# A change to a kernel

A Trainium2 kernel in raw Bass. Each change is traced through the code before it is run; then its result is given, and at the end why.

## The inputs

From the reference program:

~~~python
kernel_name = 'mk_adaln_ffn_d1_seqx_r4_ea4fd5'
_drawn_inputs = setup_inputs
def setup_inputs(seed: int=0):
    np.random.seed(seed)
    _w = jnp.asarray
    def _rec_inputs():
        import jax
        import jax.numpy as jnp
        _rk = jax.random.key(seed)
        x = -0.000125 + 0.9999 * jax.random.normal(jax.random.fold_in(_rk, 1), (32, 64, 1024), jnp.float32)
        _lenS = 64 - jax.random.randint(jax.random.fold_in(_rk, 7), (32,), 0, max(1, 64 // 4) + 1, jnp.int32)
        _lenS2 = 64 - jax.random.randint(jax.random.fold_in(_rk, 8), (32,), 0, max(1, 64 // 4) + 1, jnp.int32)
        itok_B_0_7 = jax.random.randint(jax.random.fold_in(_rk, 11), (32,), 0, 8, jnp.int32)
        return (x, itok_B_0_7)
    x, itok_B_0_7 = _rec_inputs()
    def _L0_cond_setup():
        import jax, jax.numpy as jnp
        import numpy as np
        TOP_K = 2
        LANG_BIAS = 5.0
        SCALING = 32.0 / 16.0
        LANGUAGE_PAD_ID = -1
        key = jax.random.key(seed)
        ks = jax.random.split(key, 6)
        B, T, D, O, E, R = (4, 512, 1024, 1024, 8, 16)
        x = jax.random.normal(ks[0], (B, T, D), dtype=jnp.float32)
        language_ids = jax.random.randint(ks[1], (B,), 0, E).astype(jnp.int64)
        W = jax.random.normal(ks[2], (O, D), dtype=jnp.float32) * (1.0 / np.sqrt(D))
        Wr = jax.random.normal(ks[3], (E, D), dtype=jnp.float32) * (1.0 / np.sqrt(D))
        A = jax.random.normal(ks[4], (E, R, D), dtype=jnp.float32) * (1.0 / np.sqrt(D))
        Bm = jax.random.normal(ks[5], (O, R), dtype=jnp.float32) * 0.0
        Bm = jnp.broadcast_to(Bm, (E, O, R)) + jax.random.normal(ks[5], (E, O, R), dtype=jnp.float32) * 0.02
        return {'x': x, 'language_ids': language_ids, 'W': W, 'Wr': Wr, 'A': A, 'B': Bm}
    _L0_cond_all = _L0_cond_setup()
    _L0_cond_in = {k: v for k, v in _L0_cond_all.items() if k in ('W', 'Wr', 'A', 'B')}
    del _L0_cond_all
    def _L0_ffn_setup():
        import jax, jax.numpy as jnp
        import numpy as np
        OUT, IN, RANK = (1024, 1024, 256)
        B, T = (4, 1024)
        key = jax.random.key(seed)
        kx, ku, ks, kv = jax.random.split(key, 4)
        x = jax.random.normal(kx, (B, T, IN), dtype=jnp.float32)
        U = jax.random.normal(ku, (OUT, RANK), dtype=jnp.float32) / np.sqrt(OUT)
        S = jax.random.uniform(ks, (RANK,), dtype=jnp.float32, minval=0.1, maxval=10.0)
        S = jnp.sort(S)[::-1]
        V = jax.random.normal(kv, (IN, RANK), dtype=jnp.float32) / np.sqrt(IN)
        return {'x': x, 'U': U, 'S': S, 'V': V}
    _L0_ffn_all = _L0_ffn_setup()
    _L0_ffn_in = {k: v for k, v in _L0_ffn_all.items() if k in ('U', 'S', 'V')}
    del _L0_ffn_all
    return {'x': x, 'itok_B_0_7': itok_B_0_7, 'L0_cond_W': _L0_cond_in['W'], 'L0_cond_Wr': _L0_cond_in['Wr'], 'L0_cond_A': _L0_cond_in['A'], 'L0_cond_B': _L0_cond_in['B'], 'L0_ffn_U': _L0_ffn_in['U'], 'L0_ffn_S': _L0_ffn_in['S'], 'L0_ffn_V': _L0_ffn_in['V']}
def setup_inputs(seed=0):
    import zlib
    import numpy as np
    out = dict(_drawn_inputs(seed))
    spreads = {}
    factors = {'L0_cond_Wr': 4.052}
    for name, (base, spread) in spreads.items():
        noise = np.random.default_rng([zlib.crc32(name.encode()), seed]).standard_normal(out[name].shape)
        drawn = base * np.exp(spread * noise) if base else spread * noise
        out[name] = jnp.asarray(drawn.astype(out[name].dtype))
    for name, factor in factors.items():
        out[name] = (out[name] * factor).astype(out[name].dtype)
    return out
~~~

## The kernel

This version passes the check below. Parts that the changes do not touch are left out, as marked.

~~~python
from contextlib import ExitStack
import concourse.bass as bass
from concourse import mybir
F32 = mybir.dt.float32
F32R = mybir.dt.float32r
I32 = mybir.dt.int32
U32 = mybir.dt.uint32
ALU = mybir.AluOpType
ACT = mybir.ActivationFunctionType
LANG_BIAS = 5.0
SCALING = 32.0 / 16.0
def adaln_ffn(nc, xt, x, ids, VW, W, AW, B, U, S, out):
    P = 128
    TILES, _, DC, _ = xt.shape
    D = DC * P
    E = 8
    ER = AW.shape[2] - E
    R = ER // E
    OC, _, HQ = W.shape
    O = OC * P
    RANK = U.shape[1] * P
    MC = RANK // P
    BANK = 512
    HALF = D // BANK
    CPB = BANK // P
    LOG = ER
    Z0 = ER + E
    COLS = ER + E + RANK
# ... lines 29 to 31 left out
    XR = 6
    GATE_STEPS = 7
    FINS = 4
    assert ER == P and O == D and DC == 2 * MH and RANK * 2 == BANK and COLS <= BANK
    x_v = x.rearrange("(g p) d -> g p d", p=P)
    out_v = out.rearrange("b t d -> (b t) d").rearrange("(g p) d -> g p d", p=P)
    with ExitStack() as ctx:
        def sb(name, shape, dt):
            return ctx.enter_context(nc.sbuf_tensor(name, shape, dt))
        def bank(name):
            return ctx.enter_context(nc.psum_tensor(name, [P, BANK], F32))
        def sem(name):
            return ctx.enter_context(nc.semaphore(name))
        x_all = sb("x_all", [P, XR, D], F32)
        xt_raw = sb("xt_raw", [P, XTR, DC, P], F32)
        xT_hi = sb("xT_hi", [P, 2, DC, P], F32R)
        xT_lo = sb("xT_lo", [P, 2, DC, P], F32R)
        vw_raw = sb("vw_raw", [P, OC, RANK + HQ], F32)
# ... lines 50 to 52 left out
        v_hi = sb("v_hi", [P, OC, RANK], F32R)
        v_lo = sb("v_lo", [P, OC, RANK], F32R)
        aw_raw = sb("aw_raw", [P, DC, ER + E], F32)
        b_raw = sb("b_raw", [P, OC, ER], F32)
        b_hi = sb("b_hi", [P, OC, ER], F32R)
        b_lo = sb("b_lo", [P, OC, ER], F32R)
        proj_hi = sb("proj_hi", [P, DC, COLS], F32R)
        proj_lo = sb("proj_lo", [P, DC, COLS], F32R)
        u_raw = sb("u_raw", [P, MC, O], F32)
        us_hi = sb("us_hi", [P, MC, O], F32R)
        us_lo = sb("us_lo", [P, MC, O], F32R)
        s_col = sb("s_col", [P, MC], F32)
        bv_hi = sb("bv_hi", [P, RANK], F32R)
        bv_lo = sb("bv_lo", [P, RANK], F32R)
        ident = sb("ident", [P, P], F32)
        zeros = sb("zeros", [P, P], F32R)
        ids_i = sb("ids_i", [P, TILES], I32)
        ids_f = sb("ids_f", [P, TILES], F32)
        iota_e = sb("iota_e", [P, E], F32)
        target = sb("target", [P, TILES, E], F32)
        logit = sb("logit", [P, E], F32)
# ... lines 74 to 78 left out
        rsum = sb("rsum", [P, 1], F32)
        chosen = sb("chosen", [P, 2, E], F32)
        pick = sb("pick", [P, 2, E], F32)
        gate = sb("gate", [P, E], F32)
        gh = sb("gh", [P, ER], F32)
        ghT_hi = sb("ghT_hi", [P, P], F32R)
        ghT_lo = sb("ghT_lo", [P, P], F32R)
        z_sb = sb("z_sb", [P, RANK], F32)
        zs = sb("zs", [P, 5, P], F32)
        zh = w_hi[:, :, :].rearrange("p c n -> p (c n)")[:, 0:2 * 7 * P].rearrange("p (q j n) -> p q j n", q=2, j=7)
        zl = w_lo[:, :, :].rearrange("p c n -> p (c n)")[:, 0:2 * 7 * P].rearrange("p (q j n) -> p q j n", q=2, j=7)
        y = vw_raw[:, :, :].rearrange("p c n -> p (c n)")[:, 0:MC * O].rearrange("p (m o) -> p m o", m=MC)
        tsum = vw_raw[:, :, :].rearrange("p c n -> p (c n)")[:, MC * O:2 * MC * O].rearrange("p (j n) -> p j n", n=BANK)
        ups = vw_raw[:, :, :].rearrange("p c n -> p (c n)")[:, 2 * MC * O:2 * MC * O + 3 * BANK].rearrange(
            "p (j n) -> p j n", n=BANK)
        th = v_hi[:, :, :].rearrange("p c n -> p (c n)").rearrange("p (j n) -> p j n", n=BANK)
        tl = v_lo[:, :, :].rearrange("p c n -> p (c n)").rearrange("p (j n) -> p j n", n=BANK)
        pj = [bank("pj0"), bank("pj1")]
        fin = [bank(f"fin{n}") for n in range(FINS)]
        gt = bank("gt")
        zt = bank("zt")
        bv_ps = zt[:, RANK:2 * RANK]
# ... lines 101 to 109 left out
        x_load = [sem(f"x_load{j}") for j in range(XR)]
        stored = [sem(f"stored{j}") for j in range(XR)]
# ... lines 112 to 126 left out
        us_lo_done = sem("us_lo_done")
# ... lines 128 to 141 left out
        z_copied = sem("z_copied")
        zt_done = sem("zt_done")
        x22_copied = sem("x22_copied")
        sums_done = sem("sums_done")
        za_hi = sem("za_hi")
        za_lo = sem("za_lo")
        zb_hi = sem("zb_hi")
        zb_lo = sem("zb_lo")
        y_done = sem("y_done")
        tsum_done = sem("tsum_done")
        th_done = sem("th_done")
        tl_done = sem("tl_done")
        prod = sem("prod")
        u_copied = sem("u_copied")
        fin_read = sem("fin_read")
        side_add = sem("side_add")
        end_prod = sem("end_prod")
# ... lines 159 to 171 stand in the diff
        @block.sync
        def _(sp):
            def load_w(k):
                sp.dma_start(w_raw[:, k, :], W[k, :, :]).then_inc(w_load[k], 16)
            def load_xt(t):
                if t >= XTR:
                    sp.wait_ge(xt_lo, t - XTR + 1)
                sp.dma_start(xt_raw[:, t % XTR, :, :], xt[t, :, :, :]).then_inc(xt_load[t % XTR], 16)
            def load_x(t):
# ... lines 181 to 190 stand in the diff
            for k in (1, *range(3, OC)):
                sp.dma_start(vw_raw[:, k, :], VW[k, :, :]).then_inc(vw_load[k], 16)
            sp.dma_start(ids_i[:, :], ids).then_inc(ids_load, 16)
            load_w(0)
            load_w(1)
            sp.dma_start(aw_raw[:, :, :], AW).then_inc(aw_load, 16)
            load_xt(0)
            load_w(2)
            load_w(3)
            sp.dma_start(b_raw[:, :, :], B).then_inc(b_load, 16)
            for k in range(4, OC):
                load_w(k)
            load_xt(1)
            sp.dma_start(s_col[:, :], S).then_inc(s_load, 16)
            sp.dma_start(u_raw[:, :, :], U).then_inc(u_load, 16)
            for t in range(2, XTR):
                load_xt(t)
            for t in range(XR):
                load_x(t)
            for s in range(TILES):
                if s + XTR < TILES:
                    load_xt(s + XTR)
# ... lines 213 to 225 stand in the diff
                sp.wait_ge(stored[j], 16 * n)
        @block.gpsimd
        def _(pool):
            nc.gpsimd.memset(zeros[:, :].bitcast(F32), 0.0).then_inc(const, 1)
            nc.gpsimd.memset(ident[:, :], 0.0).then_inc(const, 1)
            pool.wait_ge(const, 2)
            nc.gpsimd.affine_select(out=ident[:, :], in_=ident[:, :], compare_op=ALU.not_equal, fill=1.0,
                                    base=0, pattern=[[-1, P]], channel_multiplier=1).then_inc(const, 1)
            for e in range(E):
                nc.gpsimd.memset(iota_e[:, e:e + 1], float(e)).then_inc(const, 1)
            def split_x(t):
                pool.wait_ge(xt_hi, t + 1)
                nc.gpsimd.tensor_sub(xT_lo[:, t % 2, :, :], xt_raw[:, t % XTR, :, :],
                                     xT_hi[:, t % 2, :, :].bitcast(F32)).then_inc(xt_lo, 1)
            def make_tsum():
                pool.wait_ge(y_done, 2)
                nc.gpsimd.tensor_sub(tsum[:, 0, :], y[:, 0, BANK:], y[:, 0, 0:BANK]).then_inc(tsum_done, 1)
                nc.gpsimd.tensor_sub(tsum[:, 2, :], y[:, 1, BANK:], y[:, 0, BANK:]).then_inc(tsum_done, 1)
                pool.wait_ge(tsum_done, 1)
                nc.gpsimd.tensor_sub(tsum[:, 1, :], y[:, 1, BANK:], tsum[:, 0, :]).then_inc(tsum_done, 1)
                pool.wait_ge(tsum_done, 3)
                nc.gpsimd.tensor_sub(tsum[:, 3, :], y[:, 1, 0:BANK], tsum[:, 1, :]).then_inc(tsum_done, 1)
            def side(t, n, j):
# ... lines 249 to 266 stand in the diff
        @block.tensor
        def _(pe):
            def triple(dst, l_hi, l_lo, r_hi, r_lo, first, last, shared=False):
                nc.tensor.matmul(dst, l_hi, r_hi, start=first, stop=False, skip_group_check=shared)
                nc.tensor.matmul(dst, l_hi, r_lo, start=False, stop=False, skip_group_check=shared)
                return nc.tensor.matmul(dst, l_lo, r_hi, start=False, stop=last, skip_group_check=shared)
            def p_dst(h, m):
                j = MH * h + m
                return fin[j // 2][:, RANK * (j % 2):RANK * (j % 2 + 1)]
            def p_first():
# ... lines 277 to 294 left out
                last.then_inc(w_used, 1)
            def p_chunk(i):
                h, k = divmod(i, OC)
                pe.wait_ge(w_lo_done, i + 1)
                if h == 0:
                    pe.wait_ge(v_lo_done, k + 1)
                for m in range(MH):
                    cols = slice(m * P, (m + 1) * P)
                    last = triple(p_dst(h, m), w_hi[:, i % WRING, cols], w_lo[:, i % WRING, cols],
                                  v_hi[:, k, :], v_lo[:, k, :], False, True, shared=True)
# ... lines 305 to 326 stand in the diff
                last.then_inc(zt_done, 1)
            def product(p, dst, x, y_hi, y_lo, first, last):
                q = p % 2
                triple(dst[:, :], zh[:, q, x, :], zl[:, q, x, :], y_hi, y_lo, first, last, shared=True).then_inc(prod, 1)
            def us(m, n):
                cols = slice(n * BANK, (n + 1) * BANK)
# ... lines 333 to 368 stand in the diff
                p7(p)
                p5(p)
                p2(p)
# ... lines 372 to 379 stand in the diff
                last.then_inc(end_prod, 1)
            def make_bv():
                pe.wait_ge(b_lo_done, 1)
                for c in range(OC):
# ... lines 384 to 392 stand in the diff
                        pe.wait_ge(aw_lo, 1)
                        pe.wait_ge(p_lo, 2)
                    if s == 0 and k in (MH, MH + 2):
                        pe.wait_ge(p_lo, k // 2 + 1)
# ... lines 397 to 414 stand in the diff
            for n in range(6):
                nc.tensor.matmul(fin[n % FINS][:, :].rearrange("p (c n) -> p c n", c=CPB), zeros[:, :],
                                 zero_row, start=True, stop=True)
            p_first()
            for i in range(1, 2 * OC):
                p_chunk(i)
# ... lines 421 to 431 stand in the diff
            p5(p)
            transpose_gh(LAST)
            p2(p)
            p4(p)
            mix(LAST)
# ... lines 437 to 453 stand in the diff
                h, k = divmod(i, OC)
                if i == 0:
                    nc.scalar.copy(w_hi[:, 0, 0:P], w_chunk(0)[:, 0:P]).then_inc(w_hi_done, 1)
                    act.wait_ge(vw_rest_load, 16)
                    nc.scalar.copy(w_hi[:, 0, P:HQ], w_chunk(0)[:, P:HQ]).then_inc(w_hi_done, 1)
                    return
                if i >= OC:
                    act.wait_ge(w_load[i - OC], 16)
                if i >= WRING:
                    act.wait_ge(w_used, i - WRING + 1)
                nc.scalar.copy(w_hi[:, i % WRING, :], w_chunk(i)).then_inc(w_hi_done, 1)
            def split_v(k):
                act.wait_ge(vw_load[k], 16)
                nc.scalar.copy(v_hi[:, k, :], vw_raw[:, k, 0:RANK]).then_inc(v_hi_done, 1)
            def split_p(b):
                act.wait_ge(w_used, OC if b < 2 else 2 * OC)
                nc.scalar.copy(proj_hi[:, 2 * b:2 * b + 2, Z0:COLS],
                               fin[b][:, :].rearrange("p (c n) -> p c n", c=2)).then_inc(p_hi, 1)
            def split_x(t):
                act.wait_ge(xt_load[t % XTR], 16 * (t // XTR + 1))
                if t >= 2:
                    act.wait_ge(pj_done, t - 1)
                nc.scalar.copy(xT_hi[:, t % 2, :, :], xt_raw[:, t % XTR, :, :]).then_inc(xt_hi, 1)
            def scale_u(m):
                nc.scalar.activation(us_hi[:, m, :], u_raw[:, m, :], ACT.Copy,
                                     scale=s_col[:, m:m + 1]).then_inc(us_hi_done, 1)
            def make_y(m):
                nc.scalar.activation(y[:, m, :], u_raw[:, m, :], ACT.Copy, scale=s_col[:, m:m + 1]).then_inc(y_done, 1)
# ... lines 482 to 532 stand in the diff
            act.wait_ge(const, 3 + E)
            nc.scalar.activation(esum[:, :], iota_e[:, 0:1], ACT.Exp).then_inc(act_warm, 1)
            act.wait_ge(act_warm, 1)
            for i in range(2 * OC):
                if i < OC:
                    split_v(i)
                split_w(i)
                if i == OC + 1:
                    act.wait_ge(aw_load, 16)
                    nc.scalar.copy(proj_hi[:, :, 0:Z0], aw_raw[:, :, :]).then_inc(aw_hi, 1)
# ... lines 543 to 545 left out
                if i == OC + 4:
                    split_x(0)
                if i == OC + 6:
                    act.wait_ge(b_load, 16)
                    nc.scalar.copy(b_hi[:, :, :], b_raw[:, :, :]).then_inc(b_hi_done, 1)
            split_p(2)
            split_p(3)
            split_x(1)
            exp_top(0)
            act.wait_ge(s_load, 16)
            act.wait_ge(u_load, 16)
            scale_u(0)
# ... lines 558 to 569 stand in the diff
                dve.wait_ge(w_hi_done, i + 2)
                nc.vector.tensor_sub(w_lo[:, i % WRING, :], w_chunk(i),
                                     w_hi[:, i % WRING, :].bitcast(F32)).then_inc(w_lo_done, 1)
            def split_v(k):
                dve.wait_ge(v_hi_done, k + 1)
                nc.vector.tensor_sub(v_lo[:, k, :], vw_raw[:, k, 0:RANK], v_hi[:, k, :].bitcast(F32)).then_inc(v_lo_done, 1)
            def split_p(b):
                dve.wait_ge(p_hi, b + 1)
                nc.vector.tensor_sub(proj_lo[:, 2 * b:2 * b + 2, Z0:COLS],
                                     fin[b][:, :].rearrange("p (c n) -> p c n", c=2),
                                     proj_hi[:, 2 * b:2 * b + 2, Z0:COLS].bitcast(F32)).then_inc(p_lo, 1)
            def scale_u(m):
                dve.wait_ge(us_hi_done, m + 1)
                nc.vector.scalar_tensor_tensor(us_lo[:, m, :], u_raw[:, m, :], s_col[:, m:m + 1],
                                               us_hi[:, m, :].bitcast(F32), ALU.mult, ALU.subtract).then_inc(us_lo_done, 1)
            def make_target():
                dve.wait_ge(ids_load, 16)
                dve.wait_ge(const, 3 + E)
                nc.vector.tensor_copy(ids_f[:, :], ids_i[:, :]).then_inc(setup, 1)
                dve.wait_ge(setup, 1)
                nc.vector.tensor_tensor(
                    target[:, :, :],
                    ids_f[:, :].rearrange("p (t o) -> p t o", o=1).to_broadcast([P, TILES, E]),
# ... lines 593 to 601 stand in the diff
                nc.vector.drain()
                nc.vector.tensor_scalar(dtop[:, :], top[:, 0:2], top[:, 0:1], None, ALU.subtract).then_inc(dtop_ready, 1)
                nc.vector.max_index(top_i[:, :], top[:, :], logit[:, :]).then_inc(gate_step, 1)
                dve.wait_ge(gate_step, n + 3)
                nc.vector.tensor_tensor(chosen[:, :, :],
                                        iota_e[:, :].rearrange("p (o e) -> p o e", o=1).to_broadcast([P, 2, E]),
# ... lines 608 to 613 stand in the diff
                dve.wait_ge(gate_step, n + 4)
                nc.vector.tensor_tensor(pick[:, :, :], chosen[:, :, :],
                                        etop[:, :].rearrange("p (j o) -> p j o", o=1).to_broadcast([P, 2, E]),
                                        ALU.mult).then_inc(gate_step, 1)
                dve.wait_ge(gate_step, n + 6)
# ... lines 619 to 625 stand in the diff
                dve.wait_ge(gt_hi, t + 1)
                nc.vector.tensor_sub(ghT_lo[:, :], gt[:, 0:P], ghT_hi[:, :].bitcast(F32)).then_inc(gt_lo, 1)
            def split_t(b):
# ... lines 629 to 642 stand in the diff
                dve.wait_ge(sums_done, n + 2)
                nc.vector.tensor_sub(zs[:, 3, :], zs[:, 0, :], zs[:, 2, :]).then_inc(sums_done, 1)
                nc.vector.tensor_sub(zs[:, 4, :], zt[:, P:RANK], zs[:, 2, :]).then_inc(sums_done, 1)
            def split_zb(p):
                dve.wait_ge(zb_hi, p + 1)
                nc.vector.tensor_sub(zl[:, p % 2, 2:7, :], zs[:, :, :],
# ... lines 649 to 705 stand in the diff
                split_w(i)
                if i == OC:
                    make_target()
                if i == OC + 1:
                    dve.wait_ge(aw_hi, 1)
                    nc.vector.tensor_sub(proj_lo[:, :, 0:Z0], aw_raw[:, :, :],
                                         proj_hi[:, :, 0:Z0].bitcast(F32)).then_inc(aw_lo, 1)
                if i == OC + 3:
                    split_p(0)
# ... lines 715 to 724 left out
            scale_u(0)
            dve.wait_ge(bv_hi_done, 1)
            nc.vector.scalar_tensor_tensor(bv_lo[:, :], bv_ps, SCALING, bv_hi[:, :].bitcast(F32),
                                           ALU.mult, ALU.subtract).then_inc(bv_lo_done, 1)
            split_gh(0)
            scale_u(1)
            gates_top(1)
            gates_apply(1)
            split_za(0)
# ... lines 734 to 756 stand in the diff
    from concourse.bass_utils import run_bass_kernel_spmd
    P = 128
    x = np.ascontiguousarray(inputs["x"])
    NB, SEQ, D = x.shape
    TILES, DC = NB * SEQ // P, D // P
    A, Wr, B, U, S, V = (np.asarray(inputs[n]) for n in
                         ("L0_cond_A", "L0_cond_Wr", "L0_cond_B", "L0_ffn_U", "L0_ffn_S", "L0_ffn_V"))
    E, R, _ = A.shape
    O, RANK = V.shape
    OC = O // P
    W = np.asarray(inputs["L0_cond_W"]).reshape(P, OC, D)
    x2 = x.reshape(NB * SEQ, D)
    laid = {
        "xt": x2.reshape(TILES, P, DC, P).transpose(0, 3, 2, 1),
        "x": x2,
        "ids": np.repeat(np.asarray(inputs["itok_B_0_7"]), SEQ).reshape(TILES, P).T,
        "VW": np.concatenate([V.reshape(P, OC, RANK), W[:, :, :D // 2]], axis=2).transpose(1, 0, 2),
        "W": W[:, :, D // 2:].transpose(1, 0, 2),
        "AW": np.concatenate([A.reshape(E * R, D).T, Wr.T], axis=1).reshape(DC, P, E * R + E).transpose(1, 0, 2),
        "B": B.reshape(E, P, O // P, R).transpose(1, 2, 0, 3).reshape(P, O // P, E * R),
        "U": U.reshape(O, RANK // P, P).transpose(2, 1, 0),
        "S": S.reshape(RANK // P, P).T,
# ... lines 779 to 789 left out
~~~

## The check

Each version is built for the chip and then run in the instruction-level simulator with its race detector on. The run must end, and the outputs must be finite and agree with the reference within bounds. A version can fail by a data race, a semaphore race, a deadlock, NaN or inf, wrong values, a read of memory that it has not written, or a refusal by the build. The simulator fills memory that was never written with NaN and refuses most reads of bytes that still belong to an earlier tile.

## Change 1, to the kernel above

~~~diff
--- before.py
+++ after.py
@@ -159,13 +159,12 @@
         end_read = sem("end_read")
         LAST = TILES - 1
         PAIRS = TILES // 2
-        SP_PAIRS = PAIRS - 1
+        FAST = PAIRS - 2
+        HEAD_PRODS = 2 * HALF
         PRODS = 7
         READS = 6
         ADDS = 3
         bank_a, bank_b, bank_c, bank_d = fin
-        def pj_bank(t):
-            return bank_c if t == 2 else pj[t % 2]
         def w_chunk(i):
             return vw_raw[:, i, RANK:RANK + HQ] if i < OC else w_raw[:, i - OC, :]
         block = ctx.enter_context(nc.Block())
@@ -181,10 +180,13 @@
                 if t >= XR:
                     sp.wait_ge(stored[t % XR], 16 * (t // XR))
                 sp.dma_start(x_all[:, t % XR, :], x_v[t, :, :]).then_inc(x_load[t % XR], 16)
+            def store_head(t):
+                sp.wait_ge(end_read, HALF * t + HALF)
+                sp.dma_start(out_v[t, :, :], x_all[:, t % XR, :]).then_inc(stored[t % XR], 16)
             def store_pair(p):
-                sp.wait_ge(fin_read, READS * p + 6)
+                sp.wait_ge(fin_read, READS * (p - 1) + 6)
                 sp.dma_start(out_v[2 * p, :, :], x_all[:, (2 * p) % XR, :]).then_inc(stored[(2 * p) % XR], 16)
-                sp.wait_ge(side_add, ADDS * p + 3)
+                sp.wait_ge(side_add, ADDS * (p - 1) + 3)
                 sp.dma_start(out_v[2 * p + 1, :, :], x_all[:, (2 * p + 1) % XR, :]).then_inc(stored[(2 * p + 1) % XR], 16)
             first = RANK + P
             sp.dma_start(vw_raw[:, 0, 0:first], VW[0, :, 0:first]).then_inc(vw_load[0], 16)
@@ -213,13 +215,15 @@
                 if s >= 6 and s % 2 == 0:
                     load_x(s)
                     load_x(s + 1)
-                if s >= 5 and s % 2 == 1:
+                if s in (4, 5):
+                    store_head(s - 4)
+                if s >= 7 and s % 2 == 1:
                     store_pair((s - 5) // 2)
-            store_pair(SP_PAIRS - 1)
+            store_pair(PAIRS - 2)
             for n in range(5):
                 t, lo, hi = ((LAST - 1, 0, BANK), (LAST - 1, BANK, D), (LAST, 0, BANK),
                              (LAST, BANK, BANK + BANK // 2), (LAST, BANK + BANK // 2, D))[n]
-                sp.wait_ge(end_read, n + 1)
+                sp.wait_ge(end_read, HEAD_PRODS + n + 1)
                 sp.dma_start(out_v[t, :, lo:hi], x_all[:, t % XR, lo:hi]).then_inc(stored[t % XR], 16)
             for j in range(XR):
                 n = len(range(j, TILES, XR)) + (2 if j == LAST % XR else 1 if j == (LAST - 1) % XR else 0)
@@ -249,18 +253,18 @@
                 cols = slice(n * BANK, (n + 1) * BANK)
                 pool.wait_ge(x_load[t % XR], 16 * (t // XR + 1))
                 nc.gpsimd.tensor_add(x_all[:, t % XR, cols], x_all[:, t % XR, cols], ups[:, j, :]).then_inc(side_add, 1)
-            for t in range(3):
+            for t in range(5):
                 split_x(t)
             make_tsum()
-            split_x(3)
-            split_x(4)
-            for p in range(SP_PAIRS):
-                pool.wait_ge(fin_read, READS * p + 1)
+            split_x(5)
+            split_x(6)
+            for p in range(1, PAIRS - 1):
+                pool.wait_ge(fin_read, READS * (p - 1) + 1)
                 side(2 * p + 1, 0, 1)
                 side(2 * p, 1, 1)
                 if 2 * p + 5 < TILES:
                     split_x(2 * p + 5)
-                pool.wait_ge(fin_read, READS * p + 3)
+                pool.wait_ge(fin_read, READS * (p - 1) + 3)
                 side(2 * p + 1, 1, 2)
                 if 2 * p + 6 < TILES:
                     split_x(2 * p + 6)
@@ -305,22 +309,24 @@
                 last.then_inc(w_used, 1)
             def project(t, k):
                 q = t % 2
-                return triple(pj_bank(t)[:, 0:COLS], xT_hi[:, q, k, :], xT_lo[:, q, k, :],
+                return triple(pj[q][:, 0:COLS], xT_hi[:, q, k, :], xT_lo[:, q, k, :],
                               proj_hi[:, k, :], proj_lo[:, k, :], k == 0, k == DC - 1)
             def transpose_gh(t):
                 pe.wait_ge(gh_done, t + 1)
                 nc.tensor.transpose(gt[:, 0:P], gh[:, :], ident[:, :]).then_inc(gt_done, 1)
             def mix(t):
                 pe.wait_ge(gt_lo, t + 1)
-                triple(pj_bank(t)[:, Z0:COLS], ghT_hi[:, :], ghT_lo[:, :], bv_hi[:, :], bv_lo[:, :],
+                triple(pj[t % 2][:, Z0:COLS], ghT_hi[:, :], ghT_lo[:, :], bv_hi[:, :], bv_lo[:, :],
                        False, True, shared=True).then_inc(z_done, 1)
             def transpose_z(t):
+                p = t // 2
                 pe.wait_ge(z_copied, t + 1)
-                if t >= 2 and t % 2 == 0:
-                    pe.wait_ge(za_lo, t // 2)
-                    pe.wait_ge(sums_done, 4 * (t // 2))
-                if t >= 2 and t % 2 == 1:
-                    pe.wait_ge(sums_done, 4 * (t // 2))
+                if p >= 1 and t % 2 == 0:
+                    pe.wait_ge(za_lo, p)
+                if p == 1 and t % 2 == 1:
+                    pe.wait_ge(zb_lo, 1)
+                if p >= 2:
+                    pe.wait_ge(sums_done, 4 * (p - 1))
                 c = RANK * (t % 2)
                 for m in range(MC):
                     last = nc.tensor.transpose(zt[:, c + m * P:c + (m + 1) * P], z_sb[:, m * P:(m + 1) * P], ident[:, :])
@@ -333,36 +339,36 @@
                 return us_hi[:, m, cols], us_lo[:, m, cols]
             def t_of(j):
                 return th[:, j, :], tl[:, j, :]
+            def free_bank(p, end_count, read_count):
+                if p == 1:
+                    pe.wait_ge(end_read, end_count)
+                else:
+                    pe.wait_ge(fin_read, READS * (p - 2) + read_count)
             def p1(p):
                 pe.wait_ge(za_lo, p + 1)
-                if p >= 1:
-                    pe.wait_ge(fin_read, READS * (p - 1) + 4)
+                free_bank(p, 1, 4)
                 product(p, bank_a, 0, *us(0, 0), True, False)
             def p6(p):
                 pe.wait_ge(zb_lo, p + 1)
-                if p >= 1:
-                    pe.wait_ge(fin_read, READS * (p - 1) + 1)
+                free_bank(p, 2, 1)
                 product(p, bank_b, 4, *t_of(1), True, True)
             def p7(p):
-                if p >= 1:
-                    pe.wait_ge(fin_read, READS * (p - 1) + 5)
+                free_bank(p, 3, 5)
                 product(p, bank_c, 5, *t_of(2), True, False)
             def p5(p):
-                if p >= 1:
-                    pe.wait_ge(fin_read, READS * (p - 1) + 6)
+                free_bank(p, 4, 6)
                 product(p, bank_d, 3, *t_of(0), True, False)
             def p2(p):
-                pe.wait_ge(u_copied, p + 1)
+                pe.wait_ge(u_copied, p)
                 product(p, bank_a, 1, *us(1, 0), False, True)
             def p4(p):
-                pe.wait_ge(fin_read, READS * p + 2)
+                pe.wait_ge(fin_read, READS * (p - 1) + 2)
                 product(p, bank_c, 2, *t_of(3), False, True)
             def p3(p):
-                pe.wait_ge(fin_read, READS * p + 3)
+                pe.wait_ge(fin_read, READS * (p - 1) + 3)
                 product(p, bank_d, 6, *us(1, 1), False, True)
             def first_part(p):
-                if p == 0:
-                    pe.wait_ge(us_lo_done, MC)
+                if p == 1:
                     pe.wait_ge(tl_done, 2)
                 p1(p)
                 p6(p)
@@ -372,8 +378,7 @@
             def second_part(p):
                 p4(p)
                 p3(p)
-            def expand_end(dst, x, lo, hi):
-                q = (PAIRS - 1) % 2
+            def expand(q, dst, x, lo, hi):
                 for m in range(MC):
                     last = triple(dst[:, 0:hi - lo], zh[:, q, x + m, :], zl[:, q, x + m, :],
                                   us_hi[:, m, lo:hi], us_lo[:, m, lo:hi], m == 0, m == MC - 1)
@@ -384,9 +389,9 @@
                     last = triple(bv_ps, b_hi[:, c, :], b_lo[:, c, :], v_hi[:, c, :], v_lo[:, c, :],
                                   c == 0, c == OC - 1)
                 last.then_inc(bv_done, 1)
-            def step(s, gh_at=1, mix_at=4):
+            def step(s, gh_at=1, mix_at=4, z_later=False):
                 pe.wait_ge(xt_lo, s + 1)
-                if s >= 3:
+                if s >= 2:
                     pe.wait_ge(z_copied, s - 1)
                 for k in range(DC):
                     if s == 0 and k == 0:
@@ -397,18 +402,31 @@
                     last = project(s, k)
                     if s >= 1 and k == gh_at:
                         transpose_gh(s - 1)
-                    if s >= 1 and k == mix_at:
+                    if s >= 1 and k == mix_at and k < DC - 1:
                         if s == 1:
                             pe.wait_ge(bv_lo_done, 1)
                         mix(s - 1)
                 last.then_inc(pj_done, 1)
                 if s == 0:
                     make_bv()
-                if s >= 1:
+                if s >= 1 and mix_at == DC - 1:
+                    mix(s - 1)
+                if s >= 1 and not z_later:
                     transpose_z(s - 1)
-                if s >= 3 and s % 2 == 1 and s < LAST:
+                if s == 2:
+                    pe.wait_ge(us_lo_done, MC)
+                    pe.wait_ge(za_lo, 1)
+                    expand(0, bank_a, 0, 0, BANK)
+                    transpose_z(1)
+                    expand(0, bank_b, 0, BANK, D)
+                if s == 3:
+                    pe.wait_ge(zb_lo, 1)
+                    expand(0, bank_c, MC, 0, BANK)
+                if s == 4:
+                    expand(0, bank_d, MC, BANK, D)
+                if s >= 5 and s % 2 == 1 and s < LAST:
                     first_part((s - 3) // 2)
-                if s >= 4 and s % 2 == 0:
+                if s >= 6 and s % 2 == 0:
                     second_part((s - 4) // 2)
             pe.wait_ge(const, 1)
             zero_row = zeros[:, :].rearrange("p (o n) -> p o n", o=1).to_broadcast([P, CPB, P])
@@ -421,11 +439,11 @@
             pe.wait_ge(const, 3)
             step(0)
             step(1)
-            step(2, gh_at=4, mix_at=6)
-            step(3, gh_at=4, mix_at=6)
-            for s in range(4, TILES):
+            step(2, gh_at=5, mix_at=DC - 1, z_later=True)
+            for s in range(3, TILES):
                 step(s)
-            p = SP_PAIRS - 1
+            p = PAIRS - 2
+            q = (PAIRS - 1) % 2
             p1(p)
             p6(p)
             p7(p)
@@ -437,17 +455,17 @@
             p3(p)
             transpose_z(LAST)
             pe.wait_ge(za_lo, PAIRS)
-            pe.wait_ge(fin_read, READS * p + 1)
-            expand_end(bank_b, 0, 0, BANK)
-            pe.wait_ge(fin_read, READS * p + 4)
-            expand_end(bank_a, 0, BANK, D)
+            pe.wait_ge(fin_read, READS * (p - 1) + 1)
+            expand(q, bank_b, 0, 0, BANK)
+            pe.wait_ge(fin_read, READS * (p - 1) + 4)
+            expand(q, bank_a, 0, BANK, D)
             pe.wait_ge(zb_lo, PAIRS)
-            pe.wait_ge(fin_read, READS * p + 5)
-            expand_end(bank_c, 2, 0, BANK)
-            pe.wait_ge(fin_read, READS * p + 6)
-            expand_end(bank_d, 2, BANK, BANK + BANK // 2)
-            pe.wait_ge(end_read, 1)
-            expand_end(bank_b, 2, BANK + BANK // 2, D)
+            pe.wait_ge(fin_read, READS * (p - 1) + 5)
+            expand(q, bank_c, MC, 0, BANK)
+            pe.wait_ge(fin_read, READS * (p - 1) + 6)
+            expand(q, bank_d, MC, BANK, BANK + BANK // 2)
+            pe.wait_ge(end_read, HEAD_PRODS + 1)
+            expand(q, bank_b, MC, BANK + BANK // 2, D)
         @block.scalar
         def _(act):
             def split_w(i):
@@ -482,51 +500,65 @@
             def split_t(b):
                 act.wait_ge(tsum_done, 2 * b + 2 if b == 1 else 3)
                 nc.scalar.copy(th[:, 2 * b:2 * b + 2, :], tsum[:, 2 * b:2 * b + 2, :]).then_inc(th_done, 1)
-            def split_za(t):
-                p = t // 2
-                act.wait_ge(zt_done, t + 1)
+            def zh_free(p):
+                if p == 2:
+                    act.wait_ge(end_prod, HEAD_PRODS)
+                if p >= 3:
+                    act.wait_ge(prod, PRODS * (p - 2))
+            def split_za(p):
+                act.wait_ge(zt_done, 2 * p + 1)
+                zh_free(p)
+                nc.scalar.copy(zh[:, p % 2, 0:MC, :], zt[:, 0:RANK].rearrange("p (m n) -> p m n", m=MC)).then_inc(za_hi, 1)
+            def split_zb_plain(p):
+                act.wait_ge(zt_done, 2 * p + 2)
+                nc.scalar.copy(zh[:, p % 2, MC:2 * MC, :],
+                               zt[:, RANK:2 * RANK].rearrange("p (m n) -> p m n", m=MC)).then_inc(zb_hi, 1)
+            def copy_x22(p):
+                act.wait_ge(zt_done, 2 * p + 2)
                 if p >= 2:
-                    act.wait_ge(prod, PRODS * (p - 1))
-                nc.scalar.copy(zh[:, p % 2, 0:MC, :], zt[:, 0:RANK].rearrange("p (m n) -> p m n", m=MC)).then_inc(za_hi, 1)
-            def split_zb(t):
-                p = t // 2
-                act.wait_ge(zt_done, t + 1)
-                if p >= 1:
                     act.wait_ge(zb_lo, p)
                 nc.scalar.copy(zs[:, 0, :], zt[:, RANK + P:2 * RANK]).then_inc(x22_copied, 1)
-                act.wait_ge(sums_done, 4 * p + 4)
+            def split_zb(p):
+                act.wait_ge(sums_done, 4 * (p - 1) + 4)
                 nc.scalar.copy(zh[:, p % 2, 2:7, :], zs[:, :, :]).then_inc(zb_hi, 1)
             def copy_u(p):
-                act.wait_ge(prod, PRODS * p + 1)
-                if p >= 1:
-                    act.wait_ge(fin_read, READS * (p - 1) + 1)
+                act.wait_ge(prod, PRODS * (p - 1) + 1)
+                if p >= 2:
+                    act.wait_ge(fin_read, READS * (p - 2) + 1)
                 nc.scalar.copy(ups[:, 0, :], bank_a[:, :]).then_inc(u_copied, 1)
-            def hand_on(t):
+            def split_gh(t):
                 act.wait_ge(gt_done, t + 1)
                 nc.scalar.copy(ghT_hi[:, :], gt[:, 0:P]).then_inc(gt_hi, 1)
+            def copy_z(t):
                 act.wait_ge(z_done, t + 1)
-                nc.scalar.copy(z_sb[:, :], pj_bank(t)[:, Z0:COLS]).then_inc(z_copied, 1)
+                nc.scalar.copy(z_sb[:, :], pj[t % 2][:, Z0:COLS]).then_inc(z_copied, 1)
             def exp_top(s):
                 act.wait_ge(dtop_ready, s + 1)
                 nc.scalar.activation(etop[:, :], dtop[:, :], ACT.Exp, accum_out=esum[:, :]).then_inc(exp_done, 1)
             def step(s):
-                if s + 1 < TILES:
-                    split_x(s + 1)
-                hand_on(s - 1)
+                copy_z(s - 1)
                 if s % 2 == 1:
-                    split_za(s - 1)
+                    split_za((s - 1) // 2)
                     exp_top(s)
-                    if s == 1:
-                        for m in range(MC):
-                            make_y(m)
-                    if s >= 3:
+                    if s >= 5:
                         copy_u((s - 3) // 2)
+                    if s + 2 < TILES:
+                        split_x(s + 2)
+                    if s < LAST:
+                        split_gh(s)
+                elif s == 2:
+                    exp_top(s)
+                    split_zb_plain(0)
+                    split_x(4)
+                    split_gh(s)
+                    for m in range(MC):
+                        make_y(m)
                 else:
-                    if s == 2:
-                        for b in range(2):
-                            split_t(b)
                     exp_top(s)
-                    split_zb(s - 1)
+                    copy_x22((s - 2) // 2)
+                    split_gh(s)
+                    split_zb((s - 2) // 2)
+                    split_x(s + 2)
             first = RANK + P
             act.dma_start(vw_raw[:, 0, first:], VW[0, :, first:]).then_inc(vw_rest_load, 16)
             act.dma_start(vw_raw[:, 2, :], VW[2, :, :]).then_inc(vw_load[2], 16)
@@ -558,12 +590,17 @@
             act.wait_ge(bv_done, 1)
             nc.scalar.activation(bv_hi[:, :], bv_ps, ACT.Copy, scale=SCALING).then_inc(bv_hi_done, 1)
             scale_u(1)
+            split_x(2)
+            split_gh(0)
             for s in range(1, TILES):
                 step(s)
-            hand_on(LAST)
-            act.wait_ge(zt_done, LAST + 1)
-            nc.scalar.copy(zh[:, (PAIRS - 1) % 2, MC:2 * MC, :],
-                           zt[:, RANK:2 * RANK].rearrange("p (m n) -> p m n", m=MC)).then_inc(zb_hi, 1)
+                if s == 3:
+                    split_t(0)
+                if s == 4:
+                    split_t(1)
+            split_gh(LAST)
+            copy_z(LAST)
+            split_zb_plain(PAIRS - 1)
         @block.vector
         def _(dve):
             def split_w(i):
@@ -593,9 +630,10 @@
                     iota_e[:, :].rearrange("p (o e) -> p o e", o=1).to_broadcast([P, TILES, E]),
                     ALU.is_equal).then_inc(setup, 1)
             def gates_top(s):
+                q = s % 2
                 n = GATE_STEPS * s
                 dve.wait_ge(pj_done, s + 1)
-                nc.vector.scalar_tensor_tensor(logit[:, :], target[:, s, :], LANG_BIAS, pj_bank(s)[:, LOG:LOG + E],
+                nc.vector.scalar_tensor_tensor(logit[:, :], target[:, s, :], LANG_BIAS, pj[q][:, LOG:LOG + E],
                                                ALU.mult, ALU.add).then_inc(gate_step, 1)
                 nc.vector.drain()
                 nc.vector.max(top[:, :], logit[:, :]).then_inc(gate_step, 1)
@@ -608,6 +646,7 @@
                                         top_i[:, 0:2].rearrange("p (j o) -> p j o", o=1).to_broadcast([P, 2, E]),
                                         ALU.is_equal).then_inc(gate_step, 1)
             def gates_apply(s):
+                q = s % 2
                 n = GATE_STEPS * s
                 dve.wait_ge(exp_done, s + 1)
                 nc.vector.reciprocal(rsum[:, :], esum[:, :]).then_inc(gate_step, 1)
@@ -619,7 +658,7 @@
                 nc.vector.tensor_add(gate[:, :], pick[:, 0, :], pick[:, 1, :]).then_inc(gate_step, 1)
                 dve.wait_ge(gate_step, n + 7)
                 nc.vector.scalar_tensor_tensor(gh[:, :].rearrange("p (e r) -> p e r", e=E),
-                                               pj_bank(s)[:, 0:ER].rearrange("p (e r) -> p e r", e=E), rsum[:, :],
+                                               pj[q][:, 0:ER].rearrange("p (e r) -> p e r", e=E), rsum[:, :],
                                                gate[:, :].rearrange("p (e o) -> p e o", o=1).to_broadcast([P, E, R]),
                                                ALU.mult, ALU.mult).then_inc(gh_done, 1)
             def split_gh(t):
@@ -629,14 +668,17 @@
                 dve.wait_ge(th_done, b + 1)
                 nc.vector.tensor_sub(tl[:, 2 * b:2 * b + 2, :], tsum[:, 2 * b:2 * b + 2, :],
                                      th[:, 2 * b:2 * b + 2, :].bitcast(F32)).then_inc(tl_done, 1)
-            def split_za(t):
-                p = t // 2
+            def split_za(p):
                 dve.wait_ge(za_hi, p + 1)
                 nc.vector.tensor_sub(zl[:, p % 2, 0:MC, :], zt[:, 0:RANK].rearrange("p (m n) -> p m n", m=MC),
                                      zh[:, p % 2, 0:MC, :].bitcast(F32)).then_inc(za_lo, 1)
+            def split_zb_plain(p):
+                dve.wait_ge(zb_hi, p + 1)
+                nc.vector.tensor_sub(zl[:, p % 2, MC:2 * MC, :], zt[:, RANK:2 * RANK].rearrange("p (m n) -> p m n", m=MC),
+                                     zh[:, p % 2, MC:2 * MC, :].bitcast(F32)).then_inc(zb_lo, 1)
             def sums(p):
-                n = 4 * p
-                dve.wait_ge(x22_copied, p + 1)
+                n = 4 * (p - 1)
+                dve.wait_ge(x22_copied, p)
                 nc.vector.tensor_add(zs[:, 1, :], zt[:, RANK:RANK + P], zs[:, 0, :]).then_inc(sums_done, 1)
                 dve.wait_ge(sums_done, n + 1)
                 nc.vector.tensor_sub(zs[:, 2, :], zs[:, 1, :], zt[:, 0:P]).then_inc(sums_done, 1)
@@ -649,57 +691,68 @@
                                      zh[:, p % 2, 2:7, :].bitcast(F32)).then_inc(zb_lo, 1)
             def up(p, j):
                 if j == 1:
-                    dve.wait_ge(u_copied, p + 1)
-                dve.wait_ge(prod, PRODS * p + j + 1)
-                if p >= 1:
-                    dve.wait_ge(side_add, ADDS * (p - 1) + 1 + j)
+                    dve.wait_ge(u_copied, p)
+                dve.wait_ge(prod, PRODS * (p - 1) + j + 1)
+                if p >= 2:
+                    dve.wait_ge(side_add, ADDS * (p - 2) + 1 + j)
                 if j == 2:
-                    dve.wait_ge(fin_read, READS * p + 1)
+                    dve.wait_ge(fin_read, READS * (p - 1) + 1)
                 nc.vector.tensor_add(ups[:, j, :], (bank_b if j == 1 else bank_c)[:, :], ups[:, j - 1, :]).then_inc(fin_read, 1)
             def residual(p, src, after, t, n):
                 cols = slice(n * BANK, (n + 1) * BANK)
                 dve.wait_ge(x_load[t % XR], 16 * (t // XR + 1))
-                dve.wait_ge(prod, PRODS * p + after)
+                dve.wait_ge(prod, PRODS * (p - 1) + after)
                 nc.vector.tensor_add(x_all[:, t % XR, cols], src[:, :], x_all[:, t % XR, cols]).then_inc(fin_read, 1)
             def xb1(p):
                 residual(p, bank_d, 4, 2 * p + 1, 1)
             def xa0(p):
                 residual(p, bank_a, 5, 2 * p, 0)
             def xb0(p):
-                dve.wait_ge(side_add, ADDS * p + 1)
+                dve.wait_ge(side_add, ADDS * (p - 1) + 1)
                 residual(p, bank_c, 6, 2 * p + 1, 0)
             def xa1(p):
-                dve.wait_ge(side_add, ADDS * p + 2)
+                dve.wait_ge(side_add, ADDS * (p - 1) + 2)
                 residual(p, bank_d, 7, 2 * p, 1)
             def residual_end(n, src, t, lo, hi):
                 dve.wait_ge(x_load[t % XR], 16 * (t // XR + 1))
                 dve.wait_ge(end_prod, n + 1)
                 nc.vector.tensor_add(x_all[:, t % XR, lo:hi], src[:, 0:hi - lo], x_all[:, t % XR, lo:hi]).then_inc(end_read, 1)
             def step(s):
-                if s == 3:
-                    for b in range(2):
-                        split_t(b)
-                if s >= 3 and s % 2 == 1:
-                    split_zb((s - 3) // 2)
+                p = (s - 3) // 2
+                if s >= 5 and s % 2 == 1:
+                    split_zb(p)
                 gates_top(s)
                 gates_apply(s)
-                if s % 2 == 1:
-                    if s >= 3 and s < LAST:
-                        p = (s - 3) // 2
-                        up(p, 1)
-                        up(p, 2)
-                        xb1(p)
-                        xa0(p)
-                    if s < LAST:
-                        split_za(s - 1)
-                        split_gh(s)
+                if s == 2:
+                    residual_end(0, bank_a, 0, 0, BANK)
+                    split_zb_plain(0)
+                    residual_end(1, bank_b, 0, BANK, D)
+                    split_gh(s)
+                elif s == 3:
+                    residual_end(2, bank_c, 1, 0, BANK)
+                    split_za(1)
+                    split_gh(s)
+                elif s == 4:
+                    sums(1)
+                    split_gh(s)
+                    residual_end(3, bank_d, 1, BANK, D)
+                    split_t(0)
+                    split_t(1)
+                elif s == LAST:
+                    up(p, 1)
+                    up(p, 2)
+                elif s % 2 == 1:
+                    up(p, 1)
+                    up(p, 2)
+                    xb1(p)
+                    xa0(p)
+                    split_za(p + 1)
+                    split_gh(s)
                 else:
                     sums((s - 2) // 2)
                     split_gh(s)
-                    if s >= 4:
-                        p = (s - 4) // 2
-                        xb0(p)
-                        xa1(p)
+                    xb0(p)
+                    xa1(p)
             for i in range(2 * OC):
                 if i < OC:
                     split_v(i)
@@ -734,23 +787,19 @@
             split_gh(1)
             for s in range(2, TILES):
                 step(s)
-            p = SP_PAIRS - 1
-            up(p, 1)
-            up(p, 2)
+            p = PAIRS - 2
             split_gh(LAST)
-            split_za(LAST - 1)
+            split_za(PAIRS - 1)
             xb1(p)
             xa0(p)
             xb0(p)
-            dve.wait_ge(zb_hi, PAIRS)
-            nc.vector.tensor_sub(zl[:, (PAIRS - 1) % 2, MC:2 * MC, :], zt[:, RANK:2 * RANK].rearrange("p (m n) -> p m n", m=MC),
-                                 zh[:, (PAIRS - 1) % 2, MC:2 * MC, :].bitcast(F32)).then_inc(zb_lo, 1)
+            split_zb_plain(PAIRS - 1)
             xa1(p)
-            residual_end(0, bank_b, LAST - 1, 0, BANK)
-            residual_end(1, bank_a, LAST - 1, BANK, D)
-            residual_end(2, bank_c, LAST, 0, BANK)
-            residual_end(3, bank_d, LAST, BANK, BANK + BANK // 2)
-            residual_end(4, bank_b, LAST, BANK + BANK // 2, D)
+            residual_end(HEAD_PRODS, bank_b, LAST - 1, 0, BANK)
+            residual_end(HEAD_PRODS + 1, bank_a, LAST - 1, BANK, D)
+            residual_end(HEAD_PRODS + 2, bank_c, LAST, 0, BANK)
+            residual_end(HEAD_PRODS + 3, bank_d, LAST, BANK, BANK + BANK // 2)
+            residual_end(HEAD_PRODS + 4, bank_b, LAST, BANK + BANK // 2, D)
 def kernel(**inputs):
     import numpy as np
     import concourse.bacc as bacc
~~~

### Trace

1. Hunks in order.
 - Constants: SP_PAIRS goes, HEAD_PRODS=4 comes (HALF=2), and pj_bank goes, so t=2 projects into pj[0]. TILES=16, PAIRS=8, LAST=15.
 - sync: store_head(0,1) on end_read; store_pair indices shift by one pair.
 - gpsimd: split_x(0..4), make_tsum, split_x(5,6), then p=1..6.
 - tensor: transpose_z waits, free_bank, expand at steps 2, 3 and 4, mix after the last projection of step 2.
 - scalar: hand_on becomes split_gh and copy_z; split_za, split_zb_plain, copy_x22 and split_zb; new step order.
 - vector: split_zb_plain, residual_end in steps 2 to 4, shifted counts.

2. Counts. Pair 0 now uses end_prod 1..4 and end_read 1..4; the tail uses 5..9, and residual_end(4..8) waits end_prod 5..9. store_head(0) waits 2, store_head(1) waits 4; the tail stores wait 5..9. Pairs 1..6 give prod 7(p-1)+j, fin_read 6(p-1)+j, side_add 3(p-1)+j. The product order p1,p6,p7,p5,p2,p4,p3 gives numbers 1..7, matching up (2,3), xb1 (4), xa0 (5), xb0 (6), xa1 (7). za_hi, za_lo, zb_hi and zb_lo still count one per pair. sums_done counts four per pair from p=1; x22_copied one. These agree.

3. xT slots. ACT order is split_x(0), (1), (2), then step 1: (3), step 2: (4), step 3: (5), step 4: (6), and so on; s=13 gives 15, s=14 would call split_x(16) through `split_x(s + 2)` with no bound. Is that out of range? For even s the else branch runs at s=14: t=16. XTR is a left-out value; `xt_load[16 % XTR]` waits 16*(16//XTR+1), an increment that load_xt(16) would make. sync's `if s + XTR < TILES` stops at t=15.

4. Testing that closely: the step loop is `for s in range(1, TILES)`; s=14 is even and not 2, so the branch copy_x22(6), split_gh(14), split_zb(6), `split_x(s + 2)` runs. In step 3's list the odd branch has `if s + 2 < TILES`, the even branch has none. split_x(16) waits for xt_load slot 16%XTR at value 16*(16//XTR+1). Loads on slot j are t=j, j+XTR, ... below 16, so their number is the count of such t; t=16 would be number 16//XTR+1 in its slot. Only 16//XTR loads with t<16 sit in that slot. The wait is one load short for any XTR, so ACT stops in step 14 for ever, unless TILES exceeds 16.

5. TILES from the inputs: x is (32, 64, 1024), NB*SEQ=2048, divided by P=128 gives TILES=16. So s runs to 15, and s=14 does occur. `xt` has TILES as its first dim, and split_x itself prints no guard: `act.wait_ge(xt_load[t % XTR], 16 * (t // XTR + 1))`, then `if t >= 2: act.wait_ge(pj_done, t - 1)`. No early return. In the old code the call was guarded by `if s + 1 < TILES`. The step-14 wait has no producer in the printed sync loop: load_xt is called for 0, 1, 2..XTR-1, then s+XTR<16. Each fires once.

6. What hangs on it: ACT at step 14 has done copy_z(13), exp_top(14), copy_x22(6), split_gh(14), split_zb(6). Step 15's copy_z(14), split_za(7), exp_top(15) never run. DVE gates_apply(15) waits exp_done 16; PE's transpose_z(14) waits z_copied 15. The end_read counts 5..9 never come, and sync stops at the tail stores. Does an earlier place fail first?

7. Early flow, steps 1 to 3. PE step 1 projects pj[1], needs xt_lo 2; at k=1 transpose_gh(0), at k=4 waits bv_lo_done, mix(0) into pj[0]. Then transpose_z(0) waits z_copied 1: ACT step 1 copy_z(0) follows split_gh(0), which needs gt_done 1. DVE split_gh(0) gives gt_lo 1. No cycle. PE step 2 waits xt_lo 3 and z_copied 1; ACT split_x(2) waits pj_done 1. pj[0] is rewritten for t=2 after z_copied 1; gates_apply(0) finished reading pj[0] before gh_done 1, which transpose_gh(0) waited.

8. Step 2, z_later: transpose_gh(1) at k=5 waits gh_done 2; mix(1) after pj_done 3 waits gt_lo 2, from DVE split_gh(1) and ACT split_gh(1) at the end of step 1. That step first does split_za(0) (zt_done 1), exp_top(1), split_x(3) (pj_done 2). All are reached. `expand(0, bank_a, 0, ...)` waits us_lo_done 2 and za_lo 1, both before DVE step 2. bank_a and bank_b held VW sums, read by split_p(0), (1); PE waited p_lo for k in (MH, MH+2) in step 0 and 2 before it, so with p_lo 4 the banks are free (the exact lines around p_lo are partly left out, but `k // 2 + 1` reaches 4 at k=6).

9. transpose_z(1) waits z_copied 2 from ACT step 2 copy_z(1), z_done 2: fine. zt is shared: DVE split_za(0) read it before za_lo 1. Columns RANK to 2·RANK held bv_ps; bv_lo_done was waited in step 1. ACT split_zb_plain(0) waits zt_done 2; DVE's split_zb_plain(0) follows zb_hi 1; could PE's transpose_z(2) write the same zt bank at once? It waits za_lo 1 only, but z_copied 3 needs ACT copy_z(2), after split_zb_plain(0) on ACT. DVE's read of zt, giving zb_lo 1, lies in step 2 of DVE before split_gh(2); mix(2) waits gt_lo 3, and z_done 3 leads to z_copied 3. DVE is a strict FIFO by the Trainium skill, yet its page says a following op's start does not mean data landed; the read itself precedes in the same queue. Order holds through gt_lo 3.

10. Gpsimd: split_x(4) needs xt_hi 5, ACT step 2, before make_y; make_tsum waits y_done 2, then split_x(5). ACT step 3 split_x(5) waits pj_done 4, and PE step 4 needs xt_lo 5, given before make_tsum. split_t(0) after step 3 waits tsum_done 3; no return path through ACT. first_part(1) at s=5 waits tl_done 2, from DVE step 4. zh_free(2) waits end_prod 4 at s=5, given in PE step 4. These close.

11. Forecast: the early steps run, the new pair-0 path is ordered where printed, and ACT is left at step 14 waiting for a sixteenth-plus-one xt load that no line issues. This holds on every schedule, so the run stops rather than returning wrong numbers. The xt_raw slot reuse is moot, since the wait precedes the copy. One doubt is left: xt_load's declaration is among the left-out lines, though its increments are printed.

Verdict before the run: it deadlocks (chance of passing: 4 in 100).

### Result

The version deadlocked.

~~~text
DeadlockException: Deadlock detected!
simulate(): machine quiescent with 9 timeline(s) still parked — deadlock:
  Core 0: ACT is stuck at I-1639 (EventSemaphore, just before kernel.py:494): xt_load0 (Sem122) is 64 and must be >= 80. Everything found on this core that adds to it has run; SP I-111 (DMACopy, kernel.py:178) is the last in program order.
  Core 0: DVE is stuck at I-2222 (Reciprocal, kernel.py:652): exp_done (Sem162) is 15 and must be >= 16. ACT I-1647 (Activation, kernel.py:537) would add 1, but comes 5 instructions after I-1639, where ACT is stuck.
  Core 0: SP is stuck at I-151 (DMACopy, kernel.py:188): fin_read (Sem182) is 30 and must be >= 36. DVE I-2232 (TensorTensor, kernel.py:700) would add 1, but comes 5 instructions after I-2222, where DVE is stuck; 5 more instructions would add to it.
  Core 0: PL is stuck at I-266 (EventSemaphore, just before kernel.py:255): fin_read (Sem182) is 30 and must be >= 31. DVE I-2232 (TensorTensor, kernel.py:700) would add 1, but comes 5 instructions after I-2222, where DVE is stuck; 5 more instructions would add to it.
  Core 0: PE is stuck at I-1275 (EventSemaphore, just before kernel.py:332): z_copied (Sem168) is 14 and must be >= 15. ACT I-1642 (TensorCopy, kernel.py:534) would add 1, but comes 2 instructions after I-1639, where ACT is stuck; 1 more instruction would add to it.
~~~

## Trying a fix

Trace step 4 found this fault. ACT at I-1639 waits for xt_load0 >= 80, which is the sixteenfold of five loads for split_x(16), but slot 0 has received only 64. The other four parked engines follow from that wait. The even branch needs the odd branch's bound.

~~~diff
--- before.py
+++ after.py
@@ -559,5 +559,6 @@
                     split_gh(s)
                     split_zb((s - 2) // 2)
-                    split_x(s + 2)
+                    if s + 2 < TILES:
+                        split_x(s + 2)
             first = RANK + P
             act.dma_start(vw_raw[:, 0, first:], VW[0, :, first:]).then_inc(vw_rest_load, 16)
~~~

At s = 14 the bound skips only split_x(16), which no engine consumes; tiles 0 to 15 are still split once each. ACT then gives z_copied 15 and exp_done 16. The tail now runs for the first time: fin_read reaches 36, prod 42, and end_prod and end_read 9, all matching their waits. The remaining risk is a race or a wrong value that the stop hid, chiefly in the tail or in left-out lines. It looks small. Chance of passing: 91 in 100.

The patched version passed the check.

The run confirms that bounding the call ends the deadlock and that the tail finishes with right values and no reported race; the patched version was not run on a chip. The patch cures the fault: it drops a split that no projection reads and gives up no overlap and no part of the change. The printed calls `split_x(2 * p + 5)` and `split_x(2 * p + 6)` on Pool, which also reach ahead, already carry a bound.

## Why change 1 failed

The deciding rule comes from the code: a wait above the sum of all increments is never met. Before the change `if s + 1 < TILES` kept ACT's prefetch within the loaded tiles; the new even branch reaches two tiles ahead without such a bound. A chip would likely hang too (not run): the Trainium skill, under debugging hangs, names unsatisfiable semaphore waits as a usual cause.

The trace in hindsight. The forecast of the deadlock was right. Step 4 decided it, by showing the wait one load short whatever XTR is; step 5 fixed TILES at 16. XTR's value is in left-out lines, but the count did not depend on it, and the message settles it as 4.

One false step. Step 6 says "sync stops at the tail stores". SP stops earlier, in `store_pair(PAIRS - 2)`, at fin_read >= 36 (6·5+6) with 30 reached. The stops that it gives for DVE and PE match the message.

Step 11's doubt about the declaration of `xt_load` did not matter to the result. The pass of the patched version bears out steps 7 to 10, which found the early flow in order, and shows no second fault behind the first.

To carry over. When a change moves a prefetch further ahead in a pipelined loop, trace every branch of the last trips and check that the index of each prefetch call stays within the tiles that are loaded, by a bound or by the loop's range, since a wait for a tile that is never loaded cannot be met.
